# A change to a kernel

A Trainium2 kernel in raw Bass. Each change is traced through the code before it is run; then its result is given, and at the end why.

## The inputs

From the reference program:

~~~python
kernel_name = 'mk_decoder_preln_d1_seqx_r4_a1b0ee'
~~~

The reference program's inputs, by name, type and shape:

~~~text
x: float32 [4, 1024, 256]
ctx_1024: float32 [4, 64, 256]
L0_attn_W_in: float32 [256, 1024]
L0_attn_dw_kernel: float32 [4, 512]
L0_attn_pw_kernel: float32 [512, 512]
L0_attn_conv_bias: float32 [512]
L0_attn_W_x: float32 [512, 32]
L0_attn_W_dt: float32 [16, 512]
L0_attn_b_dt: float32 [512]
L0_attn_A_log: float32 [512, 8]
L0_attn_D: float32 [512]
L0_attn_W_out: float32 [512, 256]
L0_xattn_Wq: float32 [256, 1024]
L0_xattn_Wk: float32 [256, 1024]
L0_xattn_Wv: float32 [256, 1024]
L0_xattn_Wo: float32 [1024, 256]
L0_xattn_bo: float32 [256]
L0_ffn_wr: float32 [256, 8]
L0_ffn_br: float32 [8]
L0_ffn_w1: float32 [8, 256, 1024]
L0_ffn_b1: float32 [8, 1024]
L0_ffn_w2: float32 [8, 1024, 256]
L0_ffn_b2: float32 [8, 256]
~~~

## The kernel

This version passes the check below. Parts that the changes do not touch are left out, as marked.

~~~python
import concourse.bass as bass
from concourse import mybir
from contextlib import ExitStack
F32 = mybir.dt.float32
I32 = mybir.dt.int32
U32 = mybir.dt.uint32
BF16 = mybir.dt.bfloat16
ALU = mybir.AluOpType
ACT = mybir.ActivationFunctionType
AX = mybir.AxisListType
P = 128
B, S, D = 4, 1024, 256
DI, NS, KC, R = 512, 8, 4, 16
H, DH, M = 16, 64, 64
E, F = 8, 1024
EPS = 1e-5
T = 512
NC = B * S // T
TJ = T // P
KD = D // P
MB = DI // P
HC = H * DH // P
KF = F // P
TT = B * S // P
NT = TT + E - 1
SCALE = DH ** -0.5
RING = 4
GP_ADDS = (1, 2, 3, 4, 6)
def wait(eng, sem, value):
    if isinstance(value, int) and value <= 0:
        return
    eng.wait_ge(sem, value)
def wait_apart(eng, sem, value, passed):
    if isinstance(value, int) and value <= 0:
        return
    eng.wait_ge(sem, value)
    eng.sem_inc(passed, 1)
class Carver:
    def __init__(self, arena):
        self.arena, self.at = arena, 0
    def __call__(self, *shape):
        n = 1
        for s in shape:
            n *= s
        part = self.arena[:, self.at:self.at + n]
        self.at += n
        names = [f"d{i}" for i in range(len(shape))]
        if len(shape) == 1:
            return part
        return part.rearrange(f"p ({' '.join(names)}) -> p {' '.join(names)}",
                              **{k: v for k, v in zip(names[1:], shape[1:])})
ARENA = 34828
def decoder_layer(nc, x, ctx_in, W_in, dwk, pwk, cbias, W_x, W_dt, b_dt, A_log, D_skip, W_out,
                  Wq, Wk, Wv, Wo, bo, wr, br, w1, b1, w2, b2, out):
    x_f = x.rearrange("b s d -> (b s) d")
    x_t = x_f.rearrange("(n p) d -> p n d", p=P)
    out_rows = out.rearrange("b s d -> (b s) d")
    def dram(name, shape):
        return nc.dram_tensor(name, shape, F32, kind="Internal").ap()
    g_dram = dram("g_dram", (B, P, KD * H * M))
    u_dram = dram("u_dram", (B, P, HC * D))
    bc_dram = dram("bc_dram", (2, 2 * NS, T))
    x2_dram = dram("x2_dram", (P, TT, D))
    xn3_dram = dram("xn3_dram", (P, TT, D))
    root = ExitStack()
    with root:
        def sem(name):
# ... lines 68 to 74 stand in the diff
        scores_all = sb_in(root, "scores_all", [P, TT, E])
        bank = [root.enter_context(nc.psum_tensor(f"bank{i}", [P, 512], F32)) for i in range(4)]
        pair_a = root.enter_context(nc.psum_tensor("pair_a", [P, 1024], F32))
        pair_b = root.enter_context(nc.psum_tensor("pair_b", [P, 1024], F32))
        arena = sb_in(root, "arena", [P, ARENA])
        w1_in, w2_in = sem("w1_in"), sem("w2_in")
        experts = Carver(arena)
        w1_sb, w2_sb = experts(E, KD, F), experts(E, KF, D)
        def load_experts(eng):
            for e in range(E):
                eng.dma_start(w1_sb[:, e], w1[e].rearrange("(k p) f -> p k f", p=P)).then_inc(w1_in, 16)
# ... lines 86 to 105 stand in the diff
        self.w_dt = sb("w_dt", [R, DI])
        self.w_out = sb("w_out", [P, MB, D])
        self.taps = sb("taps", [P, MB, KC])
        self.conv_bias = sb("conv_bias", [P, MB])
        self.dt_bias = sb("dt_bias", [P, MB])
        self.d_skip = sb("d_skip", [P, MB])
        self.a_log = sb("a_log", [P, MB, NS])
        self.bo = sb("bo", [P, D])
# ... lines 114 to 121 stand in the diff
            (self.w_out, W_out.rearrange("(k p) n -> p k n", p=P)),
            (self.conv_bias, cbias.rearrange("(m p) -> p m", p=P)),
            (self.dt_bias, b_dt.rearrange("(m p) -> p m", p=P)),
            (self.d_skip, D_skip.rearrange("(m p) -> p m", p=P)),
            (self.a_log, A_log.rearrange("(m p) n -> p m n", p=P)),
            (self.bo, bo.partition_broadcast(P)),
            (self.wr, wr.rearrange("(k p) n -> p k n", p=P)),
            (self.br, br.partition_broadcast(P)),
        ):
            eng.dma_start(dst[:], src, allow_slow_non_contiguous=True).then_inc(self.arrived, 16)
# ... lines 132 to 267 stand in the diff
    g_sb = sb("g_att", [P, KD, H * M])
    u_sb = sb("u_att", [P, HC, D])
    part = Carver(arena)
    xa = part(TJ, D)
    xnT = part(2, KD, T)
    xp = part(MB, KC - 1 + T)
    cv = part(MB, T)
# ... lines 275 to 286 left out
    xr = sb("xr", [P, 2, TJ, D])
    xn2 = sb("xn2", [P, TJ, D])
    xn2T = sb("xn2T", [P, 2, KD, P])
    probs = sb("probs", [P, 2, H * M])
    probsT = sb("probsT", [P, HC, P])
    xn3 = part(TJ, D)
    xn3T = probsT[:].rearrange("p c t -> p (c t)").rearrange("p (k t) -> p k t", k=KD)
# ... lines 294 to 299 stand in the diff
            self.mv = sb(name + "_mv", [P, TJ, 2])
            self.ln = sb(name + "_ln", [P, TJ])
            self.r0 = sb(name + "_r0", [P, TJ])
            self.tmp = sb(name + "_tmp", [P, 3, TJ])
            self.rstd = sb(name + "_rstd", [P, TJ])
            self.shift = sb(name + "_shift", [P, TJ])
            self.dve = sem(name + "_dve")
            self.act = sem(name + "_act")
            self.done = sem(name + "_done")
# ... lines 309 to 314 stand in the diff
    ao_full, ao_free = sem("ao_full"), sem("ao_free")
    out_full = sem("out_full")
# ... lines 317 to 322 left out
    bc_stored, ring_in = sem("bc_stored"), [sem(f"ring_in{s}") for s in range(RING)]
# ... lines 324 to 364 left out
    def schedule(eng, step):
# ... lines 366 to 368 left out
        with eng.Fori(0, B - 2) as b:
            step(2 * b + 1, b, False, True, True, True, True)
            step(2 * b + 2, b + 1, True, True, True, True, True)
        step(NC - 3, NC // 2 - 2, False, True, True, True, True)
# ... lines 373 to 378 stand in the diff
            def load_ring(c, n, par):
                wait_apart(sp, ch_ready, NS * c + n - RING + 1, passed[0])
                src = bc_dram[par].rearrange("(g n) t -> g n t", n=NS)[:, n, :]
                sp.dma_start(ring[:, n % RING], src.partition_broadcast(P)).then_inc(ring_in[n % RING], 16)
            def step(c, half, starts, scan, att, conv_part, proj):
                a, f, g, par, other = c - 1, c + 1, c + 2, 0 if starts else 1, 1 if starts else 0
                if proj:
                    if not (isinstance(g, int) and g == 0):
                        wait_apart(sp, mm_full, mm_tr(f) + KD, passed[0])
                    sp.dma_start(xa, x_t[:, bass.ds(TJ * g, TJ), :]).then_inc(xa_in, 16)
                if scan:
                    wait_apart(sp, x2_stored[par], 16 * half + 16, passed[0])
                    wait_apart(sp, norm3.done, TJ * c + TJ, passed[0])
                    sp.dma_start(xr[:, par], x_t[:, bass.ds(TJ * c, TJ), :]).then_inc(xr_in[par], 16)
                    for n in range(RING, NS):
                        load_ring(c, n, par)
                if conv_part:
                    wait_apart(sp, tb_free, tb_bc(f) + 2, passed[0])
                    sp.dma_start(bc_dram[other], xd[R:R + 2 * NS, :]).then_inc(bc_stored, 16)
                    wait_apart(sp, bc_stored, 16 * f + 16, passed[0])
# ... lines 399 to 404 stand in the diff
                    wait_apart(sp, ao_full, TJ * c, passed[0])
                    sp.dma_start(u_sb[:], u_dram[bass.ds(half, 1)].rearrange(
                        "o p (k n) -> (o p) k n", k=HC)).then_inc(u_in, 16)
                if att:
                    wait_apart(sp, ao_free, TJ * a + TJ + 1, passed[0])
# ... lines 410 to 415 stand in the diff
            sp.wait_ge(xn3_stored, 16 * (NC + 1))
        @block.gpsimd
        def _(pool):
# ... lines 419 to 423 left out
            pool.sem_inc(et_full, 2)
            pool.sem_inc(x2_stored[0], 16)
# ... lines 426 to 432 stand in the diff
                if n == 0:
                    pool.wait_ge(ch_ready, NS * c + 1)
# ... lines 435 to 438 left out
            def step(c, half, starts, scan, att, conv_part, proj):
                a, f, g, par, other = c - 1, c + 1, c + 2, 0 if starts else 1, 1 if starts else 0
                def dbu(c, n):
# ... lines 442 to 446 left out
                    pool.wait_ge(ring_in[n % RING], 16 * (2 * c + n // RING + 1))
                    nc.gpsimd.tensor_tensor(hb[:, n % 2], u, ring[:, n % RING, 0:1, :].broadcast_to([P, MB, T]),
                                            ALU.mult).then_inc(dbu_ready, 1)
                def add_up(n):
                    pool.wait_ge(ch_ready, NS * c + n + 1)
                    wait(pool, yg_added, YG * c + GP_ADDS.index(n))
# ... lines 453 to 484 left out
                if conv_part:
                    pool.wait_ge(delta_ready, f + 1)
                    wait(pool, dbu_ready, NS * f)
                    nc.gpsimd.tensor_tensor(u, delta[:, other], xc, ALU.mult).then_inc(u_ready, 1)
# ... lines 489 to 494 stand in the diff
                                            W.bo[:, None, :].broadcast_to([P, TJ, D]),
                                            ALU.add).then_inc(bo_added, 1)
# ... lines 497 to 507 stand in the diff
                act.wait_ge(n.dve, LN_DVE * base + 2 * TJ)
                nc.scalar.activation(n.ln[:], n.mv[:, :, 1], ACT.Ln, bias=eps_col[:, 0:1]).then_inc(n.act, 1)
                act.wait_ge(n.act, 2 * base + 1)
                nc.scalar.activation(n.r0[:], n.ln[:], ACT.Exp, scale=-0.5).then_inc(n.act, 1)
            def normalise(n, base, src, dst):
                act.wait_ge(n.dve, LN_DVE * base + LN_DVE)
# ... lines 514 to 516 left out
            def step(c, half, starts, scan, att, conv_part, proj):
                a, f, g, par, other = c - 1, c + 1, c + 2, 0 if starts else 1, 1 if starts else 0
                def decay(c, n, parity):
                    wait(act, h_ready, MB * (NS * c + n - 1))
                    for m in range(MB):
                        nc.scalar.activation(dA[:, n % 2, m], delta[:, parity, m], ACT.Exp,
                                             scale=a_neg[:, m, n:n + 1]).then_inc(da_ready, 1)
# ... lines 524 to 526 left out
                def z_out():
                    wait(act, y_ready, f)
                    for m in range(MB):
                        act.wait_ge(mm_full, mm_z(f) + m + 1)
                        nc.scalar.activation(zg[:, m], mm[m % 2][:], ACT.Copy).then_inc(mm_free, 1)
                def ln2_turned(a, j):
                    act.wait_ge(tb_full, tb_ln2(a, j) + 1)
                    nc.scalar.activation(xn2T[:, j % 2].rearrange("p k t -> p (k t)"), tb[:, 0:KD * P],
                                         ACT.Copy).then_inc(tb_free, 1)
                def exponentials(j):
# ... lines 537 to 539 left out
                    nc.scalar.activation(probs[:, j % 2], probs[:, j % 2], ACT.Exp, scale=SCALE).then_inc(exp_ready, 1)
                def probs_turned(j):
# ... lines 542 to 544 left out
                    wait(act, ao_full, TJ * a + j)
                    nc.scalar.activation(probsT[:].rearrange("p c t -> p (c t)"), pair_b[:],
                                         ACT.Copy).then_inc(et_free, 1)
                def ln1_turned():
                    for k in range(KD):
                        act.wait_ge(mm_full, mm_tr(g) + k + 1)
                        nc.scalar.activation(xnT[:, par, k], mm[k % 2][:], ACT.Copy).then_inc(mm_free, 1)
                def x_in_out(blocks):
                    if 0 in blocks:
                        wait(act, halo, g)
                    for m in blocks:
                        act.wait_ge(mm_full, mm_x(g) + m + 1)
                        nc.scalar.activation(xp[:, m, KC - 1:], mm[m % 2][:], ACT.Copy).then_inc(mm_free, 1)
                def pointwise_out(blocks):
                    if 0 in blocks:
                        wait(act, u_ready, f)
                        wait(act, yd_init, MB * f)
                    for m in blocks:
                        act.wait_ge(mm_full, mm_pw(f) + m + 1)
                        nc.scalar.activation(xc[:, m], mm[m % 2][:], ACT.Identity,
                                             bias=W.conv_bias[:, m:m + 1]).then_inc(mm_free, 1)
# ... lines 566 to 571 left out
                def low_rank_out():
                    wait(act, bc_stored, 16 * f)
                    act.wait_ge(tb_full, tb_bc(f) + 1)
                    nc.scalar.activation(xd[:], tb[0:R + 2 * NS, :], ACT.Copy).then_inc(tb_free, 1)
                def softplus_in():
                    wait(act, da_ready, MB * NS * c)
                    for m in range(MB):
                        act.wait_ge(mm_full, mm_dt(f) + m + 1)
                        src = mm[m % 2]
                        nc.scalar.activation(cv[:, m], src[:], ACT.Abs,
                                             bias=W.dt_bias[:, m:m + 1]).then_inc(softplus_act, 1)
                        nc.scalar.activation(delta[:, other, m], src[:], ACT.Relu,
                                             bias=W.dt_bias[:, m:m + 1]).then_inc(mm_free, 1)
                def softplus_out():
                    act.wait_ge(softplus_act, SOFTPLUS * f + MB)
                    nc.scalar.activation(cv, cv, ACT.Exp, scale=-1.0).then_inc(softplus_act, 1)
# ... lines 588 to 601 stand in the diff
                decays(4)
                exponentials(1)
                if conv_part:
                    pointwise_out((0,))
                decays(5)
                if conv_part:
# ... lines 608 to 621 left out
                if conv_part:
                    low_rank_out()
# ... lines 624 to 633 stand in the diff
                probs_turned(2)
# ... lines 635 to 640 stand in the diff
                    decay(f, 1, other)
                if att:
                    rstd_start(norm3, a)
                    act.wait_ge(xn3_stored, 16 * a + 16)
                    normalise(norm3, a, xr[:, other], xn3)
                if conv_part:
                    wait(act, out_full, 2 * f)
                    for m in range(MB):
                        nc.scalar.activation(y_d[:, m], xc[:, m], ACT.Copy,
                                             scale=W.d_skip[:, m:m + 1]).then_inc(yd_init, 1)
                if att:
                    for k in range(KD):
                        act.wait_ge(tb_full, tb_ln3(a, k) + 1)
                        nc.scalar.activation(xn3T[:, k], tb[:], ACT.Copy).then_inc(tb_free, 1)
                if scan:
                    rstd_start(norm2, c)
                    normalise(norm2, c, xr[:, par], xn2)
                    ln2_turned(c, 0)
                if conv_part:
                    z_out()
# ... lines 661 to 667 stand in the diff
                wait_apart(dve, n.dve, LN_DVE * base + TJ, passed[2])
                for j in range(TJ):
                    nc.vector.bn_aggr(n.mv[:, j], n.stats[:, j]).then_inc(n.dve, 1)
            def refine(n, base):
                at = LN_DVE * base + 2 * TJ
                dve.wait_ge(n.dve, at)
                dve.wait_ge(n.act, 2 * base + 2)
                nc.vector.scalar_tensor_tensor(out=n.tmp[:, 0], in0=n.mv[:, :, 1], scalar=EPS, in1=n.r0[:],
                                               op0=ALU.add, op1=ALU.mult).then_inc(n.dve, 1)
                dve.wait_ge(n.dve, at + 1)
                nc.vector.tensor_tensor(n.tmp[:, 1], n.tmp[:, 0], n.r0[:], ALU.mult).then_inc(n.dve, 1)
                dve.wait_ge(n.dve, at + 2)
                nc.vector.tensor_scalar(n.tmp[:, 2], n.tmp[:, 1], -0.5, 1.5, ALU.mult, ALU.add).then_inc(n.dve, 1)
                dve.wait_ge(n.dve, at + 3)
                nc.vector.tensor_tensor(n.rstd[:], n.tmp[:, 2], n.r0[:], ALU.mult).then_inc(n.dve, 1)
                dve.wait_ge(n.dve, at + 4)
                nc.vector.scalar_tensor_tensor(out=n.shift[:], in0=n.mv[:, :, 0], scalar=-1.0, in1=n.rstd[:],
                                               op0=ALU.mult, op1=ALU.mult).then_inc(n.dve, 1)
            def step(c, half, starts, scan, att, conv_part, proj):
                a, f, g, par, other = c - 1, c + 1, c + 2, 0 if starts else 1, 1 if starts else 0
                def scan_state(c, n, starts):
                    if n == 0:
                        wait(dve, carry_ready, NS * c)
# ... lines 691 to 702 left out
                    if n in dve_adds:
# ... lines 704 to 706 left out
                        wait(dve, yd_added, YD * c + i)
# ... lines 708 to 728 left out
                def residual(j):
# ... lines 730 to 734 left out
                    nc.vector.tensor_tensor(xr[:, other, j], ao[:, 0:D], xr[:, other, j], ALU.add).then_inc(ao_free, 1)
                def convolve(blocks, base):
                    for k in range(KC):
                        for i, m in enumerate(blocks):
                            src = xp[:, m, k:k + T]
                            if k == 0:
                                dve.wait_ge(mm_free, mm_x(f) + m + 3)
                                op = nc.vector.tensor_scalar(cv[:, m], src, W.taps[:, m, 0:1], None, ALU.mult)
                            else:
                                dve.wait_ge(conv, CONV * f + base + len(blocks) * (k - 1) + i + 1)
                                op = nc.vector.scalar_tensor_tensor(
                                    out=cv[:, m], in0=src, scalar=W.taps[:, m, k:k + 1], in1=cv[:, m],
                                    op0=ALU.mult, op1=ALU.add)
                            op.then_inc(conv, 1)
# ... lines 749 to 754 stand in the diff
                    if starts:
# ... lines 756 to 759 left out
                    wait(dve, delta_ready, f)
# ... lines 761 to 770 left out
                if proj:
                    dve.wait_ge(xa_in, 16 * g + 16)
                    wait(dve, norm1.done, TJ * g)
# ... lines 774 to 816 left out
                if att:
                    dve.wait_ge(tb_full, tb_ln3(a, KD) + 1)
                    nc.vector.tensor_tensor(scores_all[:, bass.ds(TJ * a, TJ), :],
                                            tb[:, 0:TJ * E].rearrange("p (j e) -> p j e", e=E),
                                            W.br[:, None, :].broadcast_to([P, TJ, E]),
                                            ALU.add).then_inc(tb_free, 1)
                if conv_part:
                    scan_state(f, 1, not starts)
# ... lines 825 to 831 stand in the diff
                    pe.wait_ge(mm_free, first + m + 1)
# ... lines 833 to 888 left out
                if att:
# ... lines 890 to 895 stand in the diff
                        scores(a, 2)
                        turn_probs(1)
                        ln2_turn(a, 3)
                    if conv_part:
# ... lines 900 to 914 left out
                if conv_part:
                    pe.wait_ge(tb_free, tb_bc(f) + 2)
# ... lines 917 to 922 stand in the diff
                        dst = mm_take(mm_tr(g), k)
                        for j in range(TJ):
                            last = nc.tensor.transpose(dst[:, j * P:(j + 1) * P], xa[:, j, k * P:(k + 1) * P],
                                                       ident[:])
# ... lines 927 to 929 left out
                attend(2)
# ... lines 931 to 936 stand in the diff
                    pe.wait_ge(sc_free, pa_out(c) + 1)
                    for j in range(TJ):
                        for k in range(MB):
                            last = nc.tensor.matmul(pair_a[:, j * D:(j + 1) * D], y_d[:, k, j * P:(j + 1) * P],
                                                    W.w_out[:, k], start=(k == 0), stop=(k == MB - 1))
# ... lines 942 to 967 left out
def expert_part(nc, sem, sb_in, passed, ident, scores_all, bank, pair_a, pair_b, w1_sb, w2_sb, w1_in, w2_in,
# ... lines 969 to 971 left out
    with ExitStack() as st:
        def sb(name, shape, dt=F32):
# ... lines 974 to 982 left out
        with ExitStack() as rt:
# ... lines 984 to 997 left out
            first = rb("first", [P, TT])
# ... lines 999 to 1005 left out
            base = rb("base", [P, E])
# ... lines 1007 to 1022 left out
            with nc.Block() as block:
                @block.sync
                def _(sp):
                    sp.dma_start(b1_sb[:], b1.rearrange("e (k p) -> p e k", p=P),
                                 allow_slow_non_contiguous=True).then_inc(bias_in, 16)
                    sp.dma_start(b2_sb[:], b2.partition_broadcast(P)).then_inc(bias_in, 16)
                    sp.wait_ge(bias_in, 32)
                @block.gpsimd
                def _(pool):
                    kw = dict(allow_small_or_imprecise_dtypes=True)
                    nc.gpsimd.iota(e_less[:], [[0, TT], [1, E]], base=-E, channel_multiplier=0, **kw).then_inc(consts, 1)
                    nc.gpsimd.memset(ones[:], 1.0).then_inc(consts, 1)
                    nc.gpsimd.memset(tri[:], 1.0).then_inc(const_steps, 1)
                    pool.wait_ge(const_steps, 1)
                    nc.gpsimd.affine_select(out=tri[:], in_=tri[:], compare_op=ALU.is_gt, fill=0.0, base=0,
                                            pattern=[[1, P]], channel_multiplier=-1).then_inc(consts, 1)
                    nc.gpsimd.iota(k128[:], [[0, E], [P, TT]], base=0, channel_multiplier=0, **kw).then_inc(consts, 1)
                    nc.gpsimd.iota(tile_no[:], [[1, NT], [0, E]], base=0, channel_multiplier=0, **kw).then_inc(consts, 1)
                    nc.gpsimd.iota(edges[:], [[P, NT + 1]], base=0, channel_multiplier=0, **kw).then_inc(consts, 1)
                    nc.gpsimd.iota(col_no[:], [[1, P]], base=0, channel_multiplier=0, **kw).then_inc(consts, 1)
                    nc.gpsimd.iota(part_no[:], [[0, 1]], base=0, channel_multiplier=1, **kw).then_inc(consts, 1)
                    nc.gpsimd.iota(tt_no[:], [[1, TT]], base=0, channel_multiplier=0, **kw).then_inc(consts, 1)
                    pool.wait_ge(consts, 9)
                    pool.wait_ge(route, STEPS_TILE)
                    nc.gpsimd.tensor_tensor(at_tile[:, :, 1], at_tile[:, :, 0],
                                            part_no[:, :, None].broadcast_to([P, TT, NT]), ALU.mult).then_inc(cols_ready, 1)
                    nc.gpsimd.tensor_tensor(at_tile[:, :, 2], at_tile[:, :, 0],
                                            tt_no[:, :, None].broadcast_to([P, TT, NT]), ALU.mult).then_inc(cols_ready, 1)
                @block.vector
                def _(dve):
# ... lines 1053 to 1106 left out
                def _(pe):
                    pe.wait_ge(route, 5)
                    oh = onehot[:].rearrange("p t e -> p (t e)")
                    nc.tensor.matmul(bank[0][:, 0:TT * E], tri[:], oh, start=True, stop=True).then_inc(counts_ready, 1)
                    nc.tensor.matmul(bank[1][:, 0:TT * E], ones[:], oh, start=True, stop=True).then_inc(counts_ready, 1)
                    pe.wait_ge(cols_ready, 2)
                    for t in range(TT):
                        if t % (TT // 4) == 0:
                            pe.wait_ge(rows_ready, t // (TT // 4) + 1)
                        last = nc.tensor.matmul(bank[0][:, 0:3 * NT], at_place[:, t],
                                                at_tile[:, t].rearrange("p k n -> p (k n)"),
                                                start=(t == 0), stop=(t == TT - 1))
                    last.then_inc(counts_ready, 1)
        with ExitStack() as ft:
# ... lines 1121 to 1147 left out
            with nc.Block() as block:
                @block.gpsimd
                def _(pool):
# ... lines 1151 to 1188 left out
                def _(pe):
# ... lines 1190 to 1236 left out
                def _(dve):
# ... lines 1238 to 1268 left out
                def _(act):
                    act.wait_ge(bias_in, 32)
                    def gelu(i, p):
                        e = act.value_load(tile_expert[0:1, bass.ds(i, 1)], min_val=0, max_val=E - 1)
                        act.wait_ge(hid_turned, i + 1)
                        for c in range(KF):
                            nc.scalar.activation(hidT[:, p, c], pair_b[:, c * P:(c + 1) * P], ACT.Gelu,
                                                 bias=b1_sb[:, bass.ds(e, 1), c]).then_inc(act_done, 1)
                    gelu(0, 0)
                    def step(i, k, p, more):
                        gelu(i + 1, 1 - p)
                    tiles_loop(act, step)
# ... lines 1281 to 1299 left out
~~~

## The check

Each version is built for the chip and then run in the instruction-level simulator with its race detector on. The run must end, and the outputs must be finite and agree with the reference within bounds. A version can fail by a data race, a semaphore race, a deadlock, NaN or inf, wrong values, a read of memory that it has not written, or a refusal by the build. The simulator fills memory that was never written with NaN and refuses most reads of bytes that still belong to an earlier tile.

## Change 1, to the kernel above

~~~diff
--- before.py
+++ after.py
@@ -68,7 +68,6 @@
             return root.enter_context(nc.semaphore(name))
         def sb_in(stack, name, shape, dt=F32):
             return stack.enter_context(nc.sbuf_tensor(name, shape, dt))
-        ident_ready = sem("ident_ready")
         passed = [sem("passed_sync"), sem("passed_gpsimd"), sem("passed_vector")]
         ident = sb_in(root, "ident", [P, P])
         eps_col = sb_in(root, "eps_col", [P, 1])
@@ -86,20 +85,19 @@
             for e in range(E):
                 eng.dma_start(w2_sb[:, e], w2[e].rearrange("(k p) d -> p k d", p=P)).then_inc(w2_in, 16)
         with ExitStack() as seq:
-            weights = Weights(lambda name, shape: sb_in(seq, name, shape), sem("weights_in"))
-            setup_part(nc, sem, arena, ident_ready, ident, eps_col, bank, pair_a, ctx_in,
-                       Wq, Wk, Wv, Wo, g_dram, u_dram,
-                       lambda eng: weights.load(eng, W_in, dwk, pwk, cbias, W_x, W_dt, b_dt, A_log, D_skip,
-                                                W_out, bo, wr, br))
+            weights = Weights(lambda name, shape: sb_in(seq, name, shape), sem("weights_in"),
+                              sem("w_in_arrived"))
             sequence_part(nc, sem, lambda name, shape: sb_in(seq, name, shape), arena, passed, ident, eps_col,
-                          scores_all, bank, pair_a, pair_b, x_t, weights, load_experts,
-                          g_dram, u_dram, bc_dram, x2_dram, xn3_dram)
+                          scores_all, bank, pair_a, pair_b, x_t, weights,
+                          lambda eng: weights.load(eng, W_in, dwk, pwk, cbias, W_x, W_dt, b_dt, A_log, D_skip,
+                                                   W_out, bo, wr, br),
+                          load_experts, ctx_in, Wq, Wk, Wv, Wo, g_dram, u_dram, bc_dram, x2_dram, xn3_dram)
         expert_part(nc, sem, sb_in, passed, ident, scores_all, bank, pair_a, pair_b, w1_sb, w2_sb, w1_in, w2_in,
                     b1, b2, x2_dram, xn3_dram, out_rows)
 class Weights:
-    LOADS = 12 + MB
-    def __init__(self, sb, arrived):
-        self.arrived = arrived
+    LOADS = 11 + MB
+    def __init__(self, sb, arrived, first_arrived):
+        self.arrived, self.first_arrived = arrived, first_arrived
         self.w_in = sb("w_in", [P, KD, 2 * DI])
         self.pw = sb("pw", [P, MB, DI])
         self.w_x = sb("w_x", [P, MB, R + 2 * NS])
@@ -114,8 +112,8 @@
         self.wr = sb("wr", [P, KD, E])
         self.br = sb("br", [P, E])
     def load(self, eng, W_in, dwk, pwk, cbias, W_x, W_dt, b_dt, A_log, D_skip, W_out, bo, wr, br):
+        eng.dma_start(self.w_in[:], W_in.rearrange("(k p) n -> p k n", p=P)).then_inc(self.first_arrived, 16)
         for dst, src in (
-            (self.w_in, W_in.rearrange("(k p) n -> p k n", p=P)),
             (self.pw, pwk.rearrange("(k p) n -> p k n", p=P)),
             (self.w_x, W_x.rearrange("(k p) n -> p k n", p=P)),
             (self.w_dt, W_dt),
@@ -132,136 +130,8 @@
         for m in range(MB):
             eng.dma_start(self.taps[:, m], dwk[:, m * P:(m + 1) * P].rearrange("k p -> p k"),
                           allow_slow_non_contiguous=True).then_inc(self.arrived, 16)
-def setup_part(nc, sem, arena, ident_ready, ident, eps_col, bank, pair_a, ctx_in, Wq, Wk, Wv, Wo,
-               g_dram, u_dram, load_weights):
-    BM = B * M
-    ctx_rows = ctx_in.rearrange("b m d -> (b m) d").rearrange("(k p) d -> p k d", p=P)
-    part = Carver(arena)
-    ctx_sb, ctxT = part(BM // P, D), part(KD, BM)
-    wq_sb, wk_sb, wv_sb, wo_sb = part(KD, H * DH), part(KD, H * DH), part(KD, H * DH), part(HC, D)
-    wqT = part(HC, D)
-    k_diag, v_diag = part(HC, B, P), part(HC, B, P)
-    g_sb, u_sb = part(2, H * M), part(2, 2 * D)
-    ctx_in_s, wk_in, wv_in, wq_in, wo_in = (sem(n) for n in
-                                           ("ctx_in", "wk_in", "wv_in", "wq_in", "wo_in"))
-    ident_zero, diag_zero = sem("ident_zero"), sem("diag_zero")
-    su_full, su_free = sem("su_full"), sem("su_free")
-    g_full, g_evac = sem("g_full"), sem("g_evac")
-    u_full, u_evac = sem("u_full"), sem("u_evac")
-    g_stored = [sem("g_stored0"), sem("g_stored1")]
-    u_stored = [sem("u_stored0"), sem("u_stored1")]
-    WQT0 = KD
-    KT0 = WQT0 + HC // 2
-    VT0 = KT0 + HC
-    with nc.Block() as block:
-        @block.sync
-        def _(sp):
-            sp.dma_start(ctx_sb, ctx_rows).then_inc(ctx_in_s, 16)
-            sp.dma_start(wq_sb, Wq.rearrange("(k p) n -> p k n", p=P)).then_inc(wq_in, 16)
-            sp.dma_start(wk_sb, Wk.rearrange("(k p) n -> p k n", p=P)).then_inc(wk_in, 16)
-            sp.dma_start(wv_sb, Wv.rearrange("(k p) n -> p k n", p=P)).then_inc(wv_in, 16)
-            sp.dma_start(wo_sb, Wo.rearrange("(k p) n -> p k n", p=P)).then_inc(wo_in, 16)
-            load_weights(sp)
-            for n in range(B * KD):
-                sp.wait_ge(g_evac, n + 1)
-                b, k = n // KD, n % KD
-                sp.dma_start(g_dram[b][:, k * H * M:(k + 1) * H * M],
-                             g_sb[:, n % 2]).then_inc(g_stored[n % 2], 16)
-            for n in range(B * HC // 2):
-                sp.wait_ge(u_evac, n + 1)
-                b, c2 = n // (HC // 2), n % (HC // 2)
-                sp.dma_start(u_dram[b][:, c2 * 2 * D:(c2 + 1) * 2 * D],
-                             u_sb[:, n % 2]).then_inc(u_stored[n % 2], 16)
-            for p in range(2):
-                sp.wait_ge(g_stored[p], 16 * (B * KD // 2))
-                sp.wait_ge(u_stored[p], 16 * (B * HC // 4))
-        @block.gpsimd
-        def _(pool):
-            nc.gpsimd.memset(ident[:], 0.0).then_inc(ident_zero, 1)
-            pool.wait_ge(ident_zero, 1)
-            nc.gpsimd.affine_select(out=ident[:], in_=ident[:], compare_op=ALU.not_equal, fill=1.0,
-                                    base=0, pattern=[[-1, P]], channel_multiplier=1).then_inc(ident_ready, 1)
-        @block.vector
-        def _(dve):
-            nc.vector.memset(eps_col[:], EPS)
-            nc.vector.memset(k_diag, 0.0).then_inc(diag_zero, 1)
-            nc.vector.memset(v_diag, 0.0).then_inc(diag_zero, 1)
-            for n in range(B * KD):
-                dve.wait_ge(g_full, n + 1)
-                if n >= 2:
-                    dve.wait_ge(g_stored[n % 2], 16 * (n // 2))
-                nc.vector.tensor_copy(g_sb[:, n % 2], pair_a[:]).then_inc(g_evac, 1)
-        @block.scalar
-        def _(act):
-            for k in range(KD):
-                act.wait_ge(su_full, k + 1)
-                nc.scalar.activation(ctxT[:, k], bank[k % 2][:, 0:BM], ACT.Copy).then_inc(su_free, 1)
-            for i in range(HC // 2):
-                act.wait_ge(su_full, WQT0 + i + 1)
-                nc.scalar.activation(wqT[:, 2 * i:2 * i + 2].rearrange("p c d -> p (c d)"),
-                                     bank[(WQT0 + i) % 2][:], ACT.Copy).then_inc(su_free, 1)
-            act.wait_ge(diag_zero, 2)
-            for which, (first, diag) in enumerate(((KT0, k_diag), (VT0, v_diag))):
-                for c in range(HC):
-                    act.wait_ge(su_full, first + c + 1)
-                    src = bank[(first + c) % 2]
-                    nc.scalar.activation(diag[0:DH, c, :, 0:M],
-                                         src[0:DH, 0:BM].rearrange("p (b m) -> p b m", b=B), ACT.Copy)
-                    nc.scalar.activation(diag[DH:P, c, :, M:P],
-                                         src[DH:P, 0:BM].rearrange("p (b m) -> p b m", b=B),
-                                         ACT.Copy).then_inc(su_free, 1)
-            for n in range(B * HC // 2):
-                act.wait_ge(u_full, n + 1)
-                if n >= 2:
-                    act.wait_ge(u_stored[n % 2], 16 * (n // 2))
-                nc.scalar.activation(u_sb[:, n % 2], bank[2 + n % 2][:], ACT.Copy).then_inc(u_evac, 1)
-        @block.tensor
-        def _(pe):
-            pe.wait_ge(ident_ready, 1)
-            pe.wait_ge(ctx_in_s, 16)
-            for k in range(KD):
-                for t in range(BM // P):
-                    last = nc.tensor.transpose(bank[k % 2][:, t * P:(t + 1) * P],
-                                               ctx_sb[:, t, k * P:(k + 1) * P], ident[:])
-                last.then_inc(su_full, 1)
-            pe.wait_ge(wq_in, 16)
-            for i in range(HC // 2):
-                pe.wait_ge(su_free, WQT0 + i - 1)
-                for c in range(2):
-                    for k in range(KD):
-                        last = nc.tensor.transpose(
-                            bank[(WQT0 + i) % 2][:, (c * KD + k) * P:(c * KD + k + 1) * P],
-                            wq_sb[:, k, (2 * i + c) * P:(2 * i + c + 1) * P], ident[:])
-                last.then_inc(su_full, 1)
-            for first, w, arrived in ((KT0, wk_sb, wk_in), (VT0, wv_sb, wv_in)):
-                pe.wait_ge(arrived, 16)
-                for c in range(HC):
-                    pe.wait_ge(su_free, first + c - 1)
-                    for k in range(KD):
-                        last = nc.tensor.matmul(bank[(first + c) % 2][:, 0:BM], w[:, k, c * P:(c + 1) * P],
-                                                ctxT[:, k], start=(k == 0), stop=(k == KD - 1))
-                    last.then_inc(su_full, 1)
-            pe.wait_ge(su_free, VT0 + HC)
-            for n in range(B * KD):
-                b, k = n // KD, n % KD
-                if n:
-                    pe.wait_ge(g_evac, n)
-                for c in range(HC):
-                    last = nc.tensor.matmul(pair_a[:, c * P:(c + 1) * P], wqT[:, c, k * P:(k + 1) * P],
-                                            k_diag[:, c, b], start=True, stop=True)
-                last.then_inc(g_full, 1)
-            pe.wait_ge(wo_in, 16)
-            for n in range(B * HC // 2):
-                b, c2 = n // (HC // 2), n % (HC // 2)
-                if n >= 2:
-                    pe.wait_ge(u_evac, n - 1)
-                for i in range(2):
-                    c = 2 * c2 + i
-                    last = nc.tensor.matmul(bank[2 + n % 2][:, i * D:(i + 1) * D], v_diag[:, c, b],
-                                            wo_sb[:, c], start=True, stop=True)
-                last.then_inc(u_full, 1)
 def sequence_part(nc, sem, sb, arena, passed, ident, eps_col, scores_all, bank, pair_a, pair_b, x_t, weights,
-                  load_experts, g_dram, u_dram, bc_dram, x2_dram, xn3_dram):
+                  load_weights, load_experts, ctx_in, Wq, Wk, Wv, Wo, g_dram, u_dram, bc_dram, x2_dram, xn3_dram):
     W = weights
     a_exp = sb("a_exp", [P, MB, NS])
     a_neg = sb("a_neg", [P, MB, NS])
@@ -294,6 +164,16 @@
     row_max = sb("row_max", [P, H])
     row_sum = sb("row_sum", [P, H])
     row_inv = sb("row_inv", [P, 2, H])
+    BM = B * M
+    flat = lambda t, names: t[:].rearrange(f"p {names} -> p ({names})")
+    pair_w = flat(g_sb, "k n").rearrange("p (s w n) -> p s w n", s=2, w=4)
+    diag = flat(u_sb, "c d").rearrange("p (s w b n) -> p s w b n", s=2, w=2, b=B)
+    wqT = xn2T[:].rearrange("p s k t -> p s (k t)")
+    g_out = probs
+    u_out = (probsT[:].rearrange("p c t -> p (c t)"), xn2[:].rearrange("p j d -> p (j d)"))
+    kv_bank = (bank[3][:, 0:BM], pair_b[:, 512:512 + BM])
+    ctx_sb = xr[:, 1, 0:BM // P]
+    ctxT = xr[:, 1, BM // P:BM // P + KD]
     class Norm:
         def __init__(self, name):
             self.stats = sb(name + "_stats", [P, TJ, 6])
@@ -309,6 +189,11 @@
     LN_DVE = 2 * TJ + 5
     norm1, norm2, norm3 = Norm("norm1"), Norm("norm2"), Norm("norm3")
     a_steps = sem("a_steps")
+    ident_zero, ident_ready, eps_ready, diag_zero = (sem(n) for n in (
+        "ident_zero", "ident_ready", "eps_ready", "diag_zero"))
+    ctx_arrived, pair_w_in = sem("ctx_arrived"), [sem("pair_w_in0"), sem("pair_w_in1")]
+    gu_full, gu_free = sem("gu_full"), sem("gu_free")
+    g_stored, u_stored = ([sem(f"{n}_stored{s}") for s in range(2)] for n in "gu")
     xa_in, xr_in = sem("xa_in"), [sem("xr_in0"), sem("xr_in1")]
     mm_full, mm_free = sem("mm_full"), sem("mm_free")
     tb_full, tb_free = sem("tb_full"), sem("tb_free")
@@ -373,6 +258,10 @@
         step(NC - 2, NC // 2 - 1, True, True, True, True, False)
         step(NC - 1, NC // 2 - 1, False, True, True, False, False)
         step(NC, NC // 2, True, False, True, False, False)
+    def gu_use(pair, what=0):
+        return KD + 5 * pair + what
+    def at(c, iteration):
+        return isinstance(c, int) and c == iteration
     with nc.Block() as block:
         @block.sync
         def _(sp):
@@ -399,6 +288,10 @@
                     for n in range(RING):
                         load_ring(f, n, other)
                 if scan and starts:
+                    if at(c, 0):
+                        for s in range(2):
+                            sp.wait_ge(g_stored[s], 16 * KD * (HC // 2))
+                            sp.wait_ge(u_stored[s], 16 * (HC // 2))
                     wait_apart(sp, sc_full, TJ * c, passed[0])
                     sp.dma_start(g_sb[:], g_dram[bass.ds(half, 1)].rearrange(
                         "o p (k n) -> (o p) k n", k=KD)).then_inc(g_in, 16)
@@ -410,6 +303,8 @@
                     sp.dma_start(x2_dram[:, bass.ds(TJ * a, TJ), :], xr[:, other]).then_inc(x2_stored[other], 16)
                     wait_apart(sp, norm3.done, TJ * a + 3 * TJ, passed[0])
                     sp.dma_start(xn3_dram[:, bass.ds(TJ * a, TJ), :], xn3).then_inc(xn3_stored, 16)
+            sp.dma_start(ctx_sb, ctx_in.rearrange("b m d -> (b m) d").rearrange("(k p) d -> p k d", p=P)
+                         ).then_inc(ctx_arrived, 16)
             schedule(sp, step)
             sp.wait_ge(x2_stored[0], 16 * (NC // 2 + 1))
             sp.wait_ge(x2_stored[1], 16 * (NC // 2 + 1))
@@ -426,7 +321,10 @@
             pool.sem_inc(x2_stored[1], 16)
             pool.sem_inc(xn3_stored, 16)
             pool.sem_inc(norm3.done, 2 * TJ)
-            pool.wait_ge(W.arrived, 16 * W.LOADS)
+            nc.gpsimd.memset(ident[:], 0.0).then_inc(ident_zero, 1)
+            pool.wait_ge(ident_zero, 1)
+            nc.gpsimd.affine_select(out=ident[:], in_=ident[:], compare_op=ALU.not_equal, fill=1.0,
+                                    base=0, pattern=[[-1, P]], channel_multiplier=1).then_inc(ident_ready, 1)
             def wait_left(c, n):
                 if isinstance(c, int) and c < 0:
                     return
@@ -489,6 +387,8 @@
                     dbu(f, 0)
                     dbu(f, 1)
                     dbu(f, 2)
+                if at(c, -1):
+                    pool.wait_ge(W.arrived, 16 * W.LOADS)
                 if scan:
                     pool.wait_ge(norm2.done, TJ * c + TJ)
                     nc.gpsimd.tensor_tensor(xr[:, par], xr[:, par],
@@ -497,11 +397,47 @@
             schedule(pool, step)
         @block.scalar
         def _(act):
-            act.wait_ge(W.arrived, 16 * W.LOADS)
-            nc.scalar.activation(a_exp[:], W.a_log[:], ACT.Exp).then_inc(a_steps, 1)
-            act.wait_ge(a_steps, 1)
-            nc.scalar.mul(a_neg[:], a_exp[:], -1.0).then_inc(a_steps, 1)
-            act.wait_ge(a_steps, 2)
+            def load_pair(pair):
+                s = pair % 2
+                for w, src in enumerate((Wq, Wk, Wv)):
+                    act.dma_start(pair_w[:, s, w].rearrange("p (k n) -> p k n", k=KD),
+                                  src[:, pair * P:(pair + 1) * P].rearrange("(k p) n -> p k n", p=P)
+                                  ).then_inc(pair_w_in[s], 16)
+                act.dma_start(pair_w[:, s, 3], Wo[pair * P:(pair + 1) * P, :]).then_inc(pair_w_in[s], 16)
+            load_weights(act)
+            load_pair(0)
+            load_pair(1)
+            act.wait_ge(eps_ready, 1)
+            def context_turned():
+                for k in range(KD):
+                    act.wait_ge(gu_full, k + 1)
+                    nc.scalar.activation(ctxT[:, k], pair_a[:, k * 512:k * 512 + BM], ACT.Copy).then_inc(gu_free, 1)
+                act.wait_ge(diag_zero, 1)
+            def make_gu(pair):
+                s = pair % 2
+                act.wait_ge(gu_full, gu_use(pair) + 1)
+                nc.scalar.activation(wqT[:, s], pair_b[:, 0:D], ACT.Copy).then_inc(gu_free, 1)
+                for w in range(2):
+                    act.wait_ge(gu_full, gu_use(pair, 1 + w) + 1)
+                    src = kv_bank[w].rearrange("p (b m) -> p b m", b=B)
+                    nc.scalar.activation(diag[0:DH, s, w, :, 0:M], src[0:DH], ACT.Copy)
+                    nc.scalar.activation(diag[DH:P, s, w, :, M:P], src[DH:P], ACT.Copy).then_inc(gu_free, 1)
+                act.wait_ge(gu_full, gu_use(pair, 3) + 1)
+                wait(act, g_stored[s], 16 * KD * (pair // 2))
+                nc.scalar.activation(g_out[:, s], pair_a[:], ACT.Copy).then_inc(gu_free, 1)
+                act.wait_ge(gu_full, gu_use(pair, 4) + 1)
+                wait(act, u_stored[s], 16 * (pair // 2))
+                nc.scalar.activation(u_out[s], pair_b[:], ACT.Copy).then_inc(gu_free, 1)
+                act.wait_ge(gu_free, gu_use(pair, 3) + 1)
+                for k in range(KD):
+                    act.dma_start(g_dram.rearrange("b p (k n) -> p b k n", k=KD)[:, :, k, pair * P:(pair + 1) * P],
+                                  g_out[:, s].rearrange("p (b k n) -> p b k n", b=B, k=KD)[:, :, k]
+                                  ).then_inc(g_stored[s], 16)
+                act.wait_ge(gu_free, gu_use(pair, 4) + 1)
+                act.dma_start(u_dram.rearrange("b p (c d) -> p b c d", c=HC)[:, :, pair],
+                              u_out[s].rearrange("p (b d) -> p b d", b=B)).then_inc(u_stored[s], 16)
+                if pair + 2 < HC:
+                    load_pair(pair + 2)
             def load_tables():
                 nc.scalar.preload_act_table_set("natural_log_exp_and_others")
             def rstd_start(n, base):
@@ -588,14 +524,26 @@
                     act.wait_ge(softplus_act, SOFTPLUS * f + MB + 1)
                     nc.scalar.activation(cv, cv, ACT.Ln, bias=1.0).then_inc(softplus_act, 1)
                 load_tables()
+                if at(c, -1):
+                    act.wait_ge(W.arrived, 16 * W.LOADS)
+                    nc.scalar.activation(a_exp[:], W.a_log[:], ACT.Exp).then_inc(a_steps, 1)
+                    act.wait_ge(a_steps, 1)
+                    nc.scalar.mul(a_neg[:], a_exp[:], -1.0).then_inc(a_steps, 1)
+                    act.wait_ge(a_steps, 2)
+                    context_turned()
+                    make_gu(0)
                 if att and not scan:
                     act.wait_ge(out_full, 2 * NC)
                     load_experts(act)
                 decays(2)
+                if at(c, 0):
+                    make_gu(2)
                 exponentials(0)
                 if att:
                     ln2_turned(a, 1)
                 decays(3)
+                if at(c, 0):
+                    make_gu(3)
                 probs_turned(0)
                 if att:
                     ln2_turned(a, 2)
@@ -624,10 +572,14 @@
                 decays(7)
                 if conv_part:
                     softplus_in()
+                if at(c, -1) or at(c, 0):
+                    softplus_out()
+                    for pair in ((1,) if at(c, -1) else (4, 5)):
+                        make_gu(pair)
                 if proj:
                     ln1_turned()
                 exponentials(3)
-                if conv_part:
+                if conv_part and not (at(c, -1) or at(c, 0)):
                     softplus_out()
                 if proj:
                     x_in_out((0, 1))
@@ -635,6 +587,9 @@
                 probs_turned(3)
                 if proj:
                     x_in_out((2, 3))
+                if at(c, 0):
+                    make_gu(6)
+                    make_gu(7)
                 if conv_part:
                     act.wait_ge(delta_ready, f + 1)
                     decay(f, 0, other)
@@ -661,7 +616,8 @@
             schedule(act, step)
         @block.vector
         def _(dve):
-            dve.wait_ge(W.arrived, 16 * W.LOADS)
+            nc.vector.memset(eps_col[:], EPS).then_inc(eps_ready, 1)
+            nc.vector.memset(diag, 0.0).then_inc(diag_zero, 1)
             def statistics(n, base, src):
                 for j in range(TJ):
                     nc.vector.bn_stats(n.stats[:, j], src[:, j]).then_inc(n.dve, 1)
@@ -749,6 +705,8 @@
                 def state(n):
                     if scan:
                         scan_state(c, n, starts)
+                if at(c, -1):
+                    dve.wait_ge(W.arrived, 16 * W.LOADS)
                 less_max(0)
                 if conv_part:
                     wait(dve, halo, f)
@@ -825,7 +783,39 @@
             schedule(dve, step)
         @block.tensor
         def _(pe):
-            pe.wait_ge(W.arrived, 16 * W.LOADS)
+            pe.wait_ge(ident_ready, 1)
+            pe.wait_ge(W.first_arrived, 16)
+            def turn_context():
+                pe.wait_ge(ctx_arrived, 16)
+                for k in range(KD):
+                    for t in range(BM // P):
+                        last = nc.tensor.transpose(pair_a[:, k * 512 + t * P:k * 512 + (t + 1) * P],
+                                                   ctx_sb[:, t, k * P:(k + 1) * P], ident[:])
+                    last.then_inc(gu_full, 1)
+            def make_gu(pair):
+                s = pair % 2
+                wq, wk, wv = (pair_w[:, s, w].rearrange("p (k n) -> p k n", k=KD) for w in range(3))
+                pe.wait_ge(pair_w_in[s], 64 * (pair // 2 + 1))
+                pe.wait_ge(gu_free, gu_use(pair))
+                for k in range(KD):
+                    last = nc.tensor.transpose(pair_b[:, k * P:(k + 1) * P], wq[:, k], ident[:])
+                last.then_inc(gu_full, 1)
+                for w, weight in enumerate((wk, wv)):
+                    for k in range(KD):
+                        last = nc.tensor.matmul(kv_bank[w], weight[:, k], ctxT[:, k],
+                                                start=(k == 0), stop=(k == KD - 1))
+                    last.then_inc(gu_full, 1)
+                pe.wait_ge(gu_free, gu_use(pair, 2))
+                for b in range(B):
+                    for k in range(KD):
+                        last = nc.tensor.matmul(pair_a[:, (b * KD + k) * P:(b * KD + k + 1) * P],
+                                                wqT[:, s, k * P:(k + 1) * P], diag[:, s, 0, b], start=True, stop=True)
+                last.then_inc(gu_full, 1)
+                pe.wait_ge(gu_free, gu_use(pair, 3))
+                for b in range(B):
+                    last = nc.tensor.matmul(pair_b[:, b * D:(b + 1) * D], diag[:, s, 1, b], pair_w[:, s, 3],
+                                            start=True, stop=True)
+                last.then_inc(gu_full, 1)
             def step(c, half, starts, scan, att, conv_part, proj):
                 a, f, g, par, other = c - 1, c + 1, c + 2, 0 if starts else 1, 1 if starts else 0
                 def mm_take(first, m):
@@ -890,6 +880,13 @@
                     ln2_turn(a, 2)
                 attend(0)
                 if conv_part:
+                    if at(c, -1):
+                        pe.wait_ge(W.arrived, 16 * W.LOADS)
+                        turn_context()
+                        make_gu(0)
+                    if at(c, 0):
+                        make_gu(2)
+                        make_gu(3)
                     pe.wait_ge(conv, CONV * (f + 1))
                 for m in range(MB):
                     if att and m == 2:
@@ -917,6 +914,9 @@
                     for m in range(MB):
                         nc.tensor.matmul(mm_take(mm_dt(f), m)[:], W.w_dt[:, m * P:(m + 1) * P], xd[0:R, :],
                                          start=True, stop=True).then_inc(mm_full, 1)
+                if at(c, -1) or at(c, 0):
+                    for pair in ((1,) if at(c, -1) else (4, 5)):
+                        make_gu(pair)
                 if proj:
                     pe.wait_ge(norm1.done, TJ * g + TJ)
                     for k in range(KD):
@@ -931,6 +931,10 @@
                 turn_probs(3)
                 if proj:
                     x_in((2, 3))
+                if at(c, 0):
+                    make_gu(6)
+                    make_gu(7)
+                    pe.wait_ge(gu_free, gu_use(HC))
                 attend(3)
                 if scan:
                     pe.wait_ge(y_ready, c + 1)
~~~

### Trace

1. Hunks in order.
- `ident_ready` moves, and `setup_part` with its block goes.
- `Weights` gets `first_arrived` for `w_in`; `LOADS` becomes `11 + MB`.
- Aliases: `pair_w` on `g_sb`, `diag` on `u_sb`, `wqT` on `xn2T`, `g_out` on `probs`, `u_out` on `probsT` and `xn2`, `ctx_sb`/`ctxT` on `xr[:, 1]`; PSUM `bank[3]`, `pair_a`, `pair_b`.
- New semaphores `gu_full`, `gu_free`, `pair_w_in`, `g_stored`, `u_stored`, `ctx_arrived`, `diag_zero`, `eps_ready`.
- Sync: ctx load, and waits at c = 0. Pool: `ident`, later W wait. Scalar: loads, `make_gu`, stores, earlier `softplus_out` at c = -1 and 0. Vector: memsets, later W wait. Tensor: `turn_context`, `make_gu`.

2. Shapes. `g_sb` holds 2*1024 = 2048 per partition, and `pair_w` is 2*4*256 = 2048. `u_sb` holds 8*256 = 2048, and `diag` is 2*2*4*128 = 2048. `xn2T` gives `wqT` 2 x 256. `probs` gives 2 x 1024, equal to `pair_a`. `probsT` and `xn2` are 1024 each, equal to `pair_b`. `ctx_sb` and `ctxT` take two rows of 256 each in `xr[:, 1]`. All agree.

3. Weight counts. The tuple now lists pw, w_x, w_dt, w_out, conv_bias, dt_bias, d_skip, a_log, bo, wr, br: 11, plus 4 taps, so 15 = `LOADS`. `w_in` is waited for by the tensor engine with `pe.wait_ge(W.first_arrived, 16)`. Vector, scalar and tensor each wait for the rest inside step -1; pool waits there before the `W.bo` add. `eps_col` is covered by `eps_ready`, `ident` by `ident_ready`.

4. `gu` counting. The tensor engine increments `gu_full` KD = 2 times for context, then 1 + 2 + 1 + 1 = 5 per pair; scalar increments `gu_free` likewise. `gu_use(0)` = 2, `gu_use(3)` = 17, `gu_use(7, 4)` = 41, `gu_use(8)` = 42. Both sides total 42.

5. PSUM in pair 0. Transposes write `pair_b[:, 0:256]`, K goes to `bank[3]`, V to `pair_b[:, 512:768]`, the other 2 KiB bank. Scalar reads bank 0 of `pair_b` while V lands in bank 1: no collision. `pe.wait_ge(gu_free, gu_use(pair, 2))` covers `wqT` and K; `gu_use(pair, 3)` covers V before `pair_b` is overwritten. The PSUM page says `first_mm` clears bits over a whole bank, not data; each finished product here needs no further accumulation, so clearing is harmless. Which name holds `bank[3]` in the steps is left out.

6. Values. The g tile order is b, k, n in `pair_a`; the store takes `[:, :, k]` to columns `k*1024 + pair*128`, the same place as the removed code's `c * P` within k. The u store writes chunk `pair` of D columns per batch, again the same layout. Off-diagonal zeros of `diag` come from the vector memset, and scalar waits for `diag_zero` before writing the blocks.

7. Does reloading a pair slot overwrite weights in use? `load_pair(pair + 2)` follows `act.wait_ge(gu_full, gu_use(pair, 4) + 1)`, which is after the last read of `pair_w[:, s]`. For `pair_w_in`, four loads give 64 per visit, and the next 64 are issued only after the tensor engine's use. Closed.

8. Deadlock. Step -1: both engines take context and pair 0 before pointwise, and pair 1 after the dt products and `softplus_in`. Step 0: the tensor engine takes 2, 3, then 4, 5 after dt, then 6, 7 after `x_in((2, 3))`. Scalar takes 2, `decays(3)`, 3, then 4, 5, then 6, 7 at matching points. `decays(3)` needs earlier vector scan states, not a tensor product behind pair 3. Sync stops at `g_stored` only after issuing the xa, xr and `load_ring(f, ...)` DMAs of step 0. No cycle shows.

9. Are sync's loads over the aliases ordered? At c = 0 sync waits `g_stored[s]` >= 16*2*4 = 128 and `u_stored[s]` >= 64: all stores of all eight pairs. The loads of `g_sb` and `u_sb` follow it, and so does the load of `xr[:, 1]` at c = 1. Those are closed.

10. Which other reuses of aliases exist? `probs` and `probsT` are next written in step 1, after scores that consume `g_sb`, which sync loads only behind the store waits; the exact `g_in` wait is left out, but the data path runs through it. `wqT` on `xn2T` is read only by the tensor engine, finished by `gu_full`.

11. `xn2` remains. Pair 7 has s = 1, so `u_out[1]` is `xn2`. Scalar copies `pair_b` there and issues `act.dma_start(u_dram..., u_out[s]...).then_inc(u_stored[s], 16)`, which brings `u_stored[1]` from 48 to 64. Later in the same step, with c = 0 and `scan`, scalar runs `rstd_start(norm2, c)` and `normalise(norm2, c, xr[:, par], xn2)`, writing the same `xn2`. Does anything make scalar learn of 64 first?

12. Scalar's own last wait on `u_stored[1]` is `wait(act, u_stored[s], 16 * (pair // 2))` with pair 7: 48, the store of pair 5. Scalar's queue order does not close it: the DMA page says only the full completion increment shows the transfer is done, so issue is not completion.

13. Could an indirect chain close it? `normalise` waits `n.dve`. That rests on vector statistics of the out product, and the tensor engine reached it after `pe.wait_ge(gu_free, gu_use(HC))`; 42 comes from scalar's copy, before the store is even issued. Only sync waits for `u_stored[1]` >= 64. What sync issues afterwards is the g load, the u load and step 1's transfers. Step 0's `xr_in[0]`, `xa_in` and the ring loads for f were issued earlier. So sync's knowledge reaches the scores of chunk 0, which themselves need `xn2T` made from this very `xn2`. `wait(act, out_full, 2 * f)` with f = 1 needs only the out product. The three hidden lines in `normalise` serve both norm2 and norm3; the caller places a norm-specific wait itself for norm3 (`xn3_stored`), and none stands before the norm2 call.

14. Pair 6 stores from `probsT`, and step 10 covers that. The store of pair 7 reading `xn2` against norm2 of chunk 0 writing it is unordered. In time the store probably finishes first, so values would likely be right; the race detector looks for an ordering, and none is printed.

15. Forecast: shapes, counts, banks and the engines' order of pairs hold. The fault met first should be a data race on `xn2` in step 0 between pair 7's DMA read and scalar's norm2 write. The remaining doubt is a wait in left-out lines.

Verdict before the run: it fails with a data race (chance of passing: 23 in 100).

### Result

The version failed with a data race.

~~~text
RaceCondition: Single-core race (core 0)
WRITE(xn2) without proper synchronization with prior op READ(xn2) that updates u_stored1 to 64, but this WRITE only waited on u_stored1 >= 48. The prior op is SDMA packets on HWDGE queue of Activation (qActDynamicHW) engines 0,1,2,3,4,5,6,7,8,9,10,11,12,13,14,15 (#71 on engine 0).
Prior Instruction I-1334 : ACT DMACopy wait:S[gu_free]>=42 out=[dt.float32@u_dram_set+1792:[[2048, 128], [262144, 4], [1, 256]]] in=[dt.float32@xn2_set:[[1024, 128], [256, 4], [1, 256]]] queue=qActDynamicHW mode=Copy oob_is_err=True cce_op=AluOpType.bypass single_packet=False ant_dge_precooked=True  update:S[u_stored1]+=16
Current Instruction I-1356 : ACT Activation wait:S[norm2_dve]>=13 out=[dt.float32@xn2_set:[[1024, 128], [1, 256]]] in=[dt.float32@xr_set:[[2048, 128], [1, 256]], dt.float32@norm2_shift_set:[[4, 128], [1, 1]], dt.float32@norm2_rstd_set:[[4, 128], [1, 1]], 0] func=ActivationFunctionType.Identity  update:S[norm2_done]++1
~~~

## Trying a fix

Steps 11 to 13 found this fault: I-1334 is pair 7's store from `xn2`, bringing `u_stored1` to 64. I-1356 is norm2's write after `norm2_dve` 13, and scalar has waited only for 48. Scalar needs the wait for 64 before that `normalise`; the other aliases follow sync's waits.

~~~diff
--- before.py
+++ after.py
@@ -610,4 +610,6 @@
                 if scan:
                     rstd_start(norm2, c)
+                    if at(c, 0):
+                        act.wait_ge(u_stored[1], 16 * (HC // 2))
                     normalise(norm2, c, xr[:, par], xn2)
                     ln2_turned(c, 0)
~~~

Slot 1 receives exactly four stores of 16, so 64 is reached and means that every read of `xn2` has ended. Scalar issued all four stores before this wait and they depend on nothing later, so no deadlock arises. `at(c, 0)` leaves the symbolic steps alone. `probs`, `probsT` and `xr[:, 1]` are reused behind sync's waits. The remaining risk is a second race in lines left out, which this one hid. Chance of passing: 87 in 100.

The patched version passed the check.

The run confirms that the added wait cures the race; the patched version was not run on a chip. It gives up only the overlap of pair 7's store with norm2's write. "the other aliases follow sync's waits" is false for `wqT = xn2T[:]...`: `ln2_turned(c, 0)` rewrites it in iteration 0, ordered by scalar's `gu_full` waits. For `probs` and `probsT` the try leans on the left-out `g_in` wait.

## Why change 1 failed

The deciding rule is in the Trainium skill's page on DMA: only the full completion increment shows that a transfer is done; issue on a queue does not. Before the change `setup_part` staged its stores in the arena, and sync waited for all of them before its block ended. A chip would be exposed too: a late DMA read would put normalised rows into chunk 7 of `u_dram`. How often is not known.

The trace in hindsight. The forecast was right, and steps 11 to 13 decided it. The recounts hold: 15 loads, `gu_use(8)` = 42, 128 and 64 for the stores.

The first result settles the doubt about hidden lines in `normalise`: no wait there saved the write. Step 10 rested on the left-out `g_in` wait, step 5 on the left-out holder of `bank[3]`, step 13 partly on left-out producers, and step 14's timing was a guess. The message bears out step 13's conclusion, and the pass of the patched version shows that the check found no further fault behind the race.

To carry over. When a change stages sync or scalar DMA stores in buffers that the main loop's compute also uses, check the last store of each slot: the next write by a compute engine must be ordered, by its own engine's wait or through another engine's, behind that store's completion, which a wait for its full increment shows; the count that guarded the previous reuse does not cover it.
